# A change to a kernel

A Trainium2 kernel in raw Bass for eight cores. Each change is traced through the code before it is run; then its result is given, and at the end why.

## The inputs

From the reference program:

~~~python
kernel_name = 'mk_adj_preln_d1_adj_r2_3d3795'
_drawn_inputs = setup_inputs
def setup_inputs(seed: int=0):
    np.random.seed(seed)
    _w = jnp.asarray
    def _rec_inputs():
        import jax
        import jax.numpy as jnp
        _gk = jax.random.key(seed)
        x = -1.394e-06 + 0.9999 * jax.random.normal(jax.random.fold_in(_gk, 1), (8192, 256), jnp.float32)
        _a = jax.random.bernoulli(jax.random.fold_in(_gk, 2), 0.000488281, (8192, 8192))
        _a = jnp.logical_or(_a, jnp.swapaxes(_a, -1, -2))
        _a = jnp.logical_or(_a, jnp.eye(8192, dtype=bool))
        adj = _a.astype(jnp.int32)
        return (x, adj)
    x, adj = _rec_inputs()
    def _L0_gnn_setup():
        import jax, jax.numpy as jnp
        import numpy as np
        N = 4096
        IN_F = 256
        OUT_F = 256
        ALPHA = 0.2
        NEG_BIG = -9000000000000000.0
        key = jax.random.key(seed)
        k1, k2, k3, k4 = jax.random.split(key, 4)
        adjacency = jax.random.randint(k1, (N, N), 0, 2, dtype=jnp.int32)
        features = jax.random.normal(k2, (N, IN_F), dtype=jnp.float32)
        W = jax.random.normal(k3, (IN_F, OUT_F), dtype=jnp.float32) * (1.0 / np.sqrt(IN_F))
        attn = jax.random.normal(k4, (2 * OUT_F, 1), dtype=jnp.float32) * 0.05
        return {'adjacency': adjacency, 'features': features, 'W': W, 'attn': attn}
    _L0_gnn_all = _L0_gnn_setup()
    _L0_gnn_in = {k: v for k, v in _L0_gnn_all.items() if k in ('W', 'attn')}
    del _L0_gnn_all
    return {'x': x, 'adj': adj, 'L0_gnn_W': _L0_gnn_in['W'], 'L0_gnn_attn': _L0_gnn_in['attn']}
def setup_inputs(seed=0):
    import zlib
    import numpy as np
    out = dict(_drawn_inputs(seed))
    spreads = {}
    factors = {}
    for name, (base, spread) in spreads.items():
        noise = np.random.default_rng([zlib.crc32(name.encode()), seed]).standard_normal(out[name].shape)
        drawn = base * np.exp(spread * noise) if base else spread * noise
        out[name] = jnp.asarray(drawn.astype(out[name].dtype))
    for name, factor in factors.items():
        out[name] = (out[name] * factor).astype(out[name].dtype)
    return out
~~~

## The kernel

This version passes the check below. Parts that the changes do not touch are left out, as marked.

~~~python
import math
from contextlib import ExitStack
import numpy as np
import concourse.bass as bass
import concourse.mybir as mybir
FP32 = mybir.dt.float32
FP16 = mybir.dt.float16
BF16 = mybir.dt.bfloat16
I32 = mybir.dt.int32
ALU = mybir.AluOpType
ACT = mybir.ActivationFunctionType
AX = mybir.AxisListType
CORES = 8
PART = 128
N, F, O = 8192, 256, 256
ROWS = N // CORES
OWN = ROWS // PART
TILES = N // PART
GROUP = OWN
GROUPS = TILES // GROUP
KC = F // PART
PAIR = 2
PAIRS = TILES // PAIR
SLOPE = 0.2
LN_EPS = 1e-5
MASKED = 9e15
WEIGHT_SCALE = 64.0
VALUE_SCALE = 1024.0
SCORE_MOST = 5.9
SCORE_LEAST = -7.7
RDEN_MOST = 1.0
EDGE = 2.0 ** 96
REST_BITS = 13
X_RING, ADJ_RING, MASK_RING, WORD_RING, VALUE_RING = 2, 4, 6, 8, 3
MASK_LEAD = 4
HELD, HELD_BEFORE, HELD_BEFORE_FIRST = 5, 1, 3
BY_ACT = (2, 5) + (4,) * (GROUPS - 2)
ACT_OUTS = 4
NORM_STEPS = 2
PACK_STEPS = 3
WARM_FIRST, WARM_SECOND, WARM_THIRD = 12, 14, 8
CHUNK = 1024
CHUNKS = N // CHUNK
FOURS = TILES // 4
def build_program(nc):
    x_dram = nc.dram_tensor("x_nodes", [GROUPS, PART, GROUP, F], FP32, kind="ExternalInput").ap()
    adj_dram = nc.dram_tensor("adj_columns", [PAIRS, PART, PAIR, ROWS], I32, kind="ExternalInput").ap()
    adj_row_dram = nc.dram_tensor("adj_rows", [OWN, PART, N], I32, kind="ExternalInput").ap()
    w_dram = nc.dram_tensor("w_rows", [PART, KC, O], FP32, kind="ExternalInput").ap()
    score_dram = nc.dram_tensor("w_columns_attn", [PART, KC * F + 2 * KC], FP32, kind="ExternalInput").ap()
    out_dram = nc.dram_tensor("out_rows", [OWN, PART, O], FP32, kind="ExternalOutput").ap()
    s2_dram = nc.dram_tensor("s2_row", [TILES, PART], FP32, kind="Internal").ap()
    ctx = ExitStack()
    with ctx:
        def sb(name, shape, dt):
            return ctx.enter_context(nc.sbuf_tensor(name, shape, dt))
        def sem(name):
            return ctx.enter_context(nc.semaphore(name))
        ident = sb("ident", [PART, PART], FP32)
        ones = sb("ones", [PART, PART], FP32)
        neg_half = sb("neg_half", [PART, GROUP], FP32)
        ln_weight = sb("ln_weight", [PART, 1], FP32)
        ln_value = sb("ln_value", [PART, 1], FP32)
        w_sb = sb("w_sb", [PART, KC, O], FP32)
        score_sb = sb("score_sb", [PART, KC * F + 2 * KC], FP32)
        wT_sb = score_sb[:, 0:KC * F].rearrange("p (c f) -> p c f", c=KC)
        attn_col = score_sb[:, KC * F:].rearrange("p (c a) -> p c a", c=KC)
        wa_bc = sb("wa_bc", [PART, 2, F], FP32)
        x_own = sb("x_own", [PART, GROUP, F], FP32)
        stats = sb("stats", [PART, TILES, 6], FP32)
        mean_var = sb("mean_var", [PART, TILES, 2], FP32)
        sum_sq = sb("sum_sq", [PART, TILES], FP32)
        act_out = sb("act_out", [PART, ACT_OUTS, F], BF16)
        neg_mean = sb("neg_mean", [PART, TILES], FP32)
        var_eps = sb("var_eps", [PART, TILES], FP32)
        rstd = sb("rstd", [PART, TILES], FP32)
        raw_s2 = sb("raw_s2", [PART, TILES], FP32)
        s2_all = sb("s2_all", [PART, TILES], FP32)
        u_all = sb("u_all", [PART, TILES], FP32)
# ... lines 80 to 82 left out
        value_scale = sb("value_scale", [PART, TILES], FP32)
        raw_s1 = sb("raw_s1", [PART, OWN], FP32)
        s1_own = sb("s1_own", [PART, OWN], FP32)
        r_own = sb("r_own", [PART, OWN], FP32)
# ... lines 87 to 105 left out
        WORDS = {"x": X_RING * GROUP * F, "centred": 2 * GROUP * F, "adj": ADJ_RING * PAIR * ROWS,
                 "mask": MASK_RING * ROWS // 2, "word": WORD_RING * ROWS,
                 "value": VALUE_RING * GROUP * (F + 2)}
        GENERAL = TILES * F + 2 * N + 4 * CHUNK + 2 * 4 * PART
# ... lines 110 to 114 left out
        def part_of(name):
            return arena[:, start[name]:start[name] + WORDS[name]]
        x_ring = part_of("x").rearrange("p (b k f) -> p b k f", b=X_RING, k=GROUP)
# ... lines 118 to 123 left out
        HIGH, REST = 0, 1
        at = 0
        g_feat = arena[:, 0:TILES * F].rearrange("p (t f) -> p t f", t=TILES)
# ... lines 127 to 136 left out
        def high_half(words):
            return words.bitcast(FP16).rearrange("p (t two) -> p t two", two=2)[:, :, 1]
        def rest_half(words):
            return words.bitcast(FP16).rearrange("p (t two) -> p t two", two=2)[:, :, 0]
        acc = [ctx.enter_context(nc.psum_tensor(f"acc{t}", [PART, 512], FP32)) for t in range(OWN)]
        ps_r = [acc[0], acc[OWN // 2]]
        ps_wa = [acc[2][:, 0:F], acc[3][:, 0:F]]
# ... lines 144 to 146 left out
        attn_loaded = sem("attn_loaded")
        x_first = [sem(f"x_first{i}") for i in range(GROUP // 2)]
        x_loaded = [sem(f"x_loaded{i}") for i in range(X_RING)]
        adj_loaded = [sem(f"adj_loaded{i}") for i in range(ADJ_RING)]
        wa_done = sem("wa_done")
        wa_ready = sem("wa_ready")
# ... lines 153 to 159 left out
        centred_ready = sem("centred_ready")
        s1_dotted = sem("s1_dotted")
        s2_dotted = sem("s2_dotted")
# ... lines 163 to 193 left out
        g_x_loaded = sem("g_x_loaded")
# ... lines 195 to 219 left out
        def x_tile(j):
            return x_own[:, j, :] if j < GROUP else x_ring[:, (j // GROUP - 1) % X_RING, j % GROUP, :]
        def group_of(n):
            return slice(n * GROUP, (n + 1) * GROUP)
        def load_flag(eng):
            eng.wait_ge(over_ready, 1)
            return eng.value_load(over_any[0:1, 0:1], min_val=0, max_val=1)
        def in_general(eng, flag, hinted, general):
            eng.wait_ge(out_stored, 16 * OWN)
            name = f"general_{eng.engine.value}"
            eng.br_eq(flag, 0, on_true=name + "_end", on_false=name).branch_hint(hinted, "LikelyTaken")
            with nc.body(name, valid_engines=[eng.engine]):
                general()
                eng.br(name + "_end")
            nc.switch_bb(name + "_end")
        def act_measured(n):
            return sum(BY_ACT[:n])
        PARTS = ((0, GROUP // 2), (GROUP // 2, GROUP)) + tuple((n * GROUP, (n + 1) * GROUP) for n in range(1, GROUPS))
        PART_STARTS = {first: p for p, (first, _) in enumerate(PARTS)}
        def tiles_of(p):
            return slice(*PARTS[p])
        def last_part(n):
            return n + 1
        def chain_before(n):
            return n * NORM_STEPS + (n + 1 if n else 0) * PACK_STEPS
        def chain_normed(p):
            return p * PACK_STEPS + max(p, 1) * NORM_STEPS
        FIRST_STEPS = (GROUP - BY_ACT[0]) // 2
        VALUES_IN = ((0, 1), (2,), (3,), (4,), (5,), (6,), (7,), ())
        HIGHS_IN = ((0, 1, 2), (3,), (4,), (5,), (6,), (7,), (), ())
        ACT_MEASURED_IN = (((), (3,), (4,), (), (), (), (), ()),) \
            + (((0,), (1,), (2,), (3,), (), (), (), ()),) * (GROUPS - 1)
        MEASURED_IN = (((), (), (5,), (6, 7), (), (), (), ()),) \
            + (((4,), (5,), (6,), (7,), (), (), (), ()),) * (GROUPS - 1)
        OWN_DOTTED_BEFORE, OWN_DOTTED_AT = (4, 5), (6, 7)
        SCORED_AT, PACK_AT = 1, 2
        CENTRED_IN = ((), (), (), (0, 1), (2, 3), (4, 5), (6, 7), ())
        DOTTED_IN = ((), (), (), (), (0, 1), (2, 3), (4, 5), (6, 7))
        block = ctx.enter_context(nc.Block())
        @block.sync
        def _(sync):
            def load_x(n):
                if n - X_RING >= 1:
                    sync.wait_ge(centred_ready, (n - X_RING + 1) * GROUP)
                sync.dma_start(x_ring[:, (n - 1) % X_RING, :, :], x_dram[n]).then_inc(x_loaded[(n - 1) % X_RING], 16)
            def load_adj(m):
                if m >= ADJ_RING:
                    sync.wait_ge(mask_ready, (m - ADJ_RING + 1) * PAIR)
                sync.dma_start(adj_ring[:, m % ADJ_RING, :, :], adj_dram[m]).then_inc(adj_loaded[m % ADJ_RING], 16)
            for i in range(GROUP // 2):
                sync.dma_start(x_own[:, 2 * i:2 * i + 2, :], x_dram[0][:, 2 * i:2 * i + 2, :]).then_inc(x_first[i], 16)
            sync.dma_start(score_sb[:, :], score_dram).then_inc(attn_loaded, 16)
            load_x(1)
            load_adj(0)
            sync.dma_start(w_sb[:, :, :], w_dram).then_inc(w_loaded, 16)
            per_group = GROUP // PAIR
            for m in range(1, PAIRS):
                if m == PAIRS // 2:
                    hinted = sync.mark_branch_hint_location()
                load_adj(m)
                if m % per_group == 1 and 2 <= m // per_group + 1 < GROUPS:
                    load_x(m // per_group + 1)
            for t in range(OWN):
                if t == OWN - 1:
                    flag = load_flag(sync)
                sync.wait_ge(out_ready, t + 1)
                sync.dma_start(out_dram[t], out_rows[:, t, :]).then_inc(out_stored, 16)
            def general():
                for n in range(GROUPS):
                    sync.dma_start(g_feat[:, group_of(n), :], x_dram[n]).then_inc(g_x_loaded, 16)
                sync.wait_ge(g_s2T_ready, 1)
                sync.dma_start(s2_dram, s2T[:, :]).then_inc(g_s2_stored, 16)
                sync.wait_ge(g_s2_stored, 16)
                s2_row = s2_dram.rearrange("(one t) p -> one (t p)", one=1)
                sync.dma_start(g_s2, s2_row.to_broadcast([PART, N])).then_inc(g_s2_loaded, 16)
                for t in range(OWN):
                    for c in range(CHUNKS):
                        n = CHUNKS * t + c
                        if n:
                            sync.wait_ge(g_adj_read, n)
                        sync.dma_start(g_adj, adj_row_dram[t][:, c * CHUNK:(c + 1) * CHUNK]).then_inc(g_adj_loaded, 16)
                    sync.wait_ge(g_out_ready, t + 1)
                    sync.dma_start(out_dram[t], out_rows[:, 0, :]).then_inc(g_out_stored, 16)
                    sync.wait_ge(g_out_stored, 16 * t + 16)
            in_general(sync, flag, hinted, general)
        @block.gpsimd
        def _(pool):
# ... lines 307 to 319 left out
        def _(act):
            def make_mask(j):
                m = j // PAIR
                if j % PAIR == 0:
                    act.wait_ge(adj_loaded[m % ADJ_RING], 16 * (m // ADJ_RING + 1))
                if j >= MASK_RING:
                    act.wait_ge(word_ready, j - MASK_RING + 1)
                nc.scalar.activation(mask[:, j % MASK_RING, :], adj_ring[:, m % ADJ_RING, j % PAIR, :], ACT.Relu,
                                     scale=EDGE).then_inc(mask_ready, 1)
            def mean_by_act(n, k):
                if n == 0:
                    act.wait_ge(x_first[k // 2], 16)
                elif k == 0:
                    act.wait_ge(x_loaded[(n - 1) % X_RING], 16 * ((n - 1) // X_RING + 1))
                j, count = n * GROUP + k, act_measured(n) + k
                if count >= ACT_OUTS:
                    act.wait_ge(act_squares_ready, count - ACT_OUTS + 1)
                nc.scalar.activation(act_out[:, count % ACT_OUTS, :], x_tile(j), ACT.Copy, scale=-1.0 / F,
                                     accum_out=neg_mean[:, j:j + 1]).then_inc(act_mean_ready, 1)
            def squares_by_act(n, k):
                j, count = n * GROUP + k, act_measured(n) + k
                act.wait_ge(act_mean_ready, count + 1)
                nc.scalar.activation(act_out[:, count % ACT_OUTS, :], x_tile(j), ACT.Square, bias=neg_mean[:, j:j + 1],
                                     accum_out=sum_sq[:, j:j + 1]).then_inc(act_squares_ready, 1)
            def centre(n, k):
                if k < BY_ACT[n]:
                    act.wait_ge(act_mean_ready, act_measured(n) + k + 1)
                elif n == 0:
                    act.wait_ge(mean_ready, (k - BY_ACT[0]) // 2 + 1)
                elif k == BY_ACT[n]:
                    act.wait_ge(mean_ready, FIRST_STEPS + n)
                if n >= 2 and k == 0:
                    act.wait_ge(value_ready, (n - 1) * GROUP)
                j = n * GROUP + k
                nc.scalar.activation(centred[:, n % 2, k, :], x_tile(j), ACT.Relu, bias=neg_mean[:, j:j + 1]) \
                    .then_inc(centred_ready, 1)
            def exps(p):
                act.wait_ge(s2_ready, p + 1)
                nc.scalar.activation(u_all[:, tiles_of(p)], s2_all[:, tiles_of(p)], ACT.Exp,
                                     bias=ln_weight[:, 0:1], scale=1.0 - SLOPE).then_inc(exp_ready, 1)
                nc.scalar.activation(d_all[:, tiles_of(p)], s2_all[:, tiles_of(p)], ACT.Exp,
                                     bias=ln_value[:, 0:1], scale=SLOPE).then_inc(exp_ready, 1)
            def value_high(n, k):
                j = n * GROUP + k
                if j in PART_STARTS:
                    act.wait_ge(scale_ready, PART_STARTS[j] + 1)
                if n >= VALUE_RING:
                    act.wait_ge(word_used, j - VALUE_RING * GROUP + 1)
                nc.scalar.activation(values[:, n % VALUE_RING, k, HIGH, 0:F], centred[:, n % 2, k, :], ACT.Copy,
                                     scale=value_scale[:, j:j + 1]).then_inc(high_ready, 1)
            def keep_wa(a):
                act.wait_ge(wa_done, a + 1)
                nc.scalar.activation(wa_bc[:, a, :], ps_wa[a], ACT.Copy).then_inc(wa_ready, 1)
            def keep_r(half):
                rows = slice(half * ROWS // 2, (half + 1) * ROWS // 2)
                act.wait_ge(r_spread, half + 1)
                nc.scalar.activation(r_bc[:, rows], ps_r[half][:, :], ACT.Copy).then_inc(r_ready, 1)
            for k in range(BY_ACT[0]):
                mean_by_act(0, k)
            for k in range(BY_ACT[0]):
                squares_by_act(0, k)
            for k in range(GROUP):
                centre(0, k)
                if k == 5:
                    keep_wa(0)
            keep_wa(1)
            measured_before = BY_ACT[1] - sum(len(tiles) for tiles in ACT_MEASURED_IN[0])
            for k in range(measured_before):
                mean_by_act(1, k)
            for k in range(measured_before):
                squares_by_act(1, k)
            act.wait_ge(const_ready, 6)
            act.wait_ge(s1_ready, 1)
            nc.scalar.activation(r_own[:, :], s1_own[:, :], ACT.Exp, bias=ln_weight[:, 0:1], scale=SLOPE - 1.0) \
                .then_inc(r_exp_ready, 1)
            make_mask(0)
            exps(0)
            keep_r(0)
            value_high(0, 0)
            keep_r(1)
            value_high(0, 1)
            make_mask(1)
            for k in HIGHS_IN[0][2:]:
                value_high(0, k)
            for j in range(2, MASK_LEAD):
                make_mask(j)
            for g in range(GROUPS):
                n = g + 1
                if g == GROUPS // 2:
                    hinted = act.mark_branch_hint_location()
                for k in range(GROUP):
                    j = g * GROUP + k
                    if g == 0 and k == SCORED_AT:
                        exps(1)
                    if n < GROUPS:
                        for i in ACT_MEASURED_IN[g][k]:
                            mean_by_act(n, i)
                    for i in HIGHS_IN[k]:
# ... lines 418 to 428 left out
            def mean_of(t):
                act.wait_ge(rden_ready, t + 1)
                if t >= 2:
                    act.wait_ge(mean_T_done, t - 1)
                nc.scalar.activation(mean_rows[:, t % 2, :], acc[t][:, 0:F], ACT.Copy, scale=rden[:, t:t + 1]) \
                    .then_inc(mean_rows_ready, 1)
            def elu_neg(t):
                act.wait_ge(h_done, t + 1)
                if t >= 2:
                    act.wait_ge(out_ready, t - 1)
                nc.scalar.activation(neg_part[:, t % 2, :], acc[t][:, F:F + O], ACT.Relu, scale=-1.0) \
                    .then_inc(neg_ready, 1)
            def elu_exp(t):
                act.wait_ge(neg_ready, t + 1)
                nc.scalar.activation(exp_part[:, t % 2, :], neg_part[:, t % 2, :], ACT.Exp, scale=-1.0) \
                    .then_inc(exp_part_ready, 1)
            for t in range(OWN + 1):
                if t < OWN:
                    mean_of(t)
                if t > 0:
                    elu_neg(t - 1)
                    elu_exp(t - 1)
            flag = load_flag(act)
            def general():
                act.wait_ge(g_x_loaded, 16 * GROUPS)
                act.wait_ge(g_shift_ready, 1)
                for j in range(TILES):
                    last = nc.scalar.activation(g_feat[:, j, :], g_feat[:, j, :], ACT.Relu, bias=shift[:, j:j + 1],
                                                scale=rstd[:, j:j + 1])
                last.then_inc(g_feat_ready, 1)
                for t in range(OWN):
                    act.wait_ge(g_max_ready, t + 1)
                    nc.scalar.activation(g_score, g_score, ACT.Exp, bias=neg_max[:, 1:2], accum_out=g_den[:, 0:1]) \
                        .then_inc(g_w_ready, 1)
                    act.wait_ge(g_h_done, t + 1)
                    nc.scalar.activation(neg_part[:, 0, :], acc[3][:, 0:O], ACT.Relu, scale=-1.0) \
                        .then_inc(g_neg_ready, 1)
                    act.wait_ge(g_neg_ready, t + 1)
                    nc.scalar.activation(exp_part[:, 0, :], neg_part[:, 0, :], ACT.Exp, scale=-1.0) \
                        .then_inc(g_exp_ready, 1)
            in_general(act, flag, hinted, general)
        @block.vector
        def _(dve):
            def measure(n, k):
                j = n * GROUP + k
                if n == 0 and k % 2 == 0:
                    dve.wait_ge(x_first[k // 2], 16)
                if n > 0 and k == BY_ACT[n]:
                    dve.wait_ge(x_loaded[(n - 1) % X_RING], 16 * ((n - 1) // X_RING + 1))
                nc.vector.bn_stats(stats[:, j, :], x_tile(j)).then_inc(stats_done, 1)
            def means(first, end, step):
                groups_begun = (end - 1) // GROUP + 1
                dve.wait_ge(stats_done, end - act_measured(groups_begun))
                for j in range(first, end):
                    last = nc.vector.bn_aggr(mean_var[:, j, :], stats[:, j, :])
                last.then_inc(aggregated, 1)
                dve.wait_ge(aggregated, step + 1)
                nc.vector.tensor_scalar(neg_mean[:, first:end], mean_var[:, first:end, 0], -1.0, None, ALU.mult) \
                    .then_inc(mean_ready, 1)
            def means_of_group(n):
                means(n * GROUP + BY_ACT[n], (n + 1) * GROUP, FIRST_STEPS + n - 1)
            def norm_step(n, i):
                g = group_of(n)
                act_tiles = slice(n * GROUP, n * GROUP + BY_ACT[n])
                dve_tiles = slice(n * GROUP + BY_ACT[n], (n + 1) * GROUP)
                if i == 0:
                    dve.wait_ge(act_squares_ready, act_measured(n + 1))
                elif i == 1:
                    dve.wait_ge(aggregated, FIRST_STEPS + n)
                else:
                    dve.wait_ge(chain_step, chain_before(n) + i)
                if i == 0:
                    op = nc.vector.tensor_scalar(var_eps[:, act_tiles], sum_sq[:, act_tiles], 1.0 / F, LN_EPS,
                                                 ALU.mult, ALU.add)
                elif i == 1:
                    op = nc.vector.tensor_scalar(var_eps[:, dve_tiles], mean_var[:, dve_tiles, 1], LN_EPS, None,
                                                 ALU.add)
                op.then_inc(chain_step, 1)
            def dot(n, k, a, raw, dotted, place):
                j = n * GROUP + k
                dve.wait_ge(centred_ready, j + 1)
                nc.vector.scalar_tensor_tensor(out=dot_out[:, place, :], in0=centred[:, n % 2, k, :], scalar=1.0,
                                               in1=wa_bc[:, a, :], op0=ALU.mult, op1=ALU.mult,
                                               accum_out=raw[:, j:j + 1]).then_inc(dotted, 1)
            def dot_s2(n, k):
                if n == 0:
                    dve.wait_ge(s1_dotted, k + 1)
                else:
                    dve.wait_ge(s2_dotted, (n - 1) * GROUP + k + 1)
                dot(n, k, 1, raw_s2, s2_dotted, k)
            def finish_s2(p):
                dve.wait_ge(s2_dotted, PARTS[p][1])
                dve.wait_ge(rstd_ready, max(p, 1))
                nc.vector.tensor_tensor(s2_all[:, tiles_of(p)], raw_s2[:, tiles_of(p)], rstd[:, tiles_of(p)],
                                        ALU.mult).then_inc(s2_ready, 1)
            def cut(high, whole):
                return nc.vector.tensor_scalar(high.bitcast(I32), whole.bitcast(I32), REST_BITS, REST_BITS,
                                               ALU.logical_shift_right, ALU.logical_shift_left)
            def pack(p):
                tiles = tiles_of(p)
                n, k = PARTS[p][0] // GROUP, PARTS[p][0] % GROUP
                column = values[:, n % VALUE_RING, k:k + PARTS[p][1] - PARTS[p][0], :, F]
                dve.wait_ge(exp_ready, 2 * p + 2)
                cut(u_high[:, tiles], u_all[:, tiles]).then_inc(chain_step, 1)
                nc.vector.tensor_tensor(value_scale[:, tiles], rstd[:, tiles], d_all[:, tiles], ALU.mult) \
                    .then_inc(scale_ready, 1)
                if n >= VALUE_RING:
                    dve.wait_ge(word_used, (n - VALUE_RING + 1) * GROUP)
                nc.vector.tensor_copy(column[:, :, HIGH], d_all[:, tiles]).then_inc(chain_step, 1)
                dve.wait_ge(chain_step, chain_normed(p) + 1)
                nc.vector.tensor_copy(high_half(u_word[:, tiles]), u_high[:, tiles]).then_inc(u_word_ready, 1)
                nc.vector.tensor_tensor(rest_half(u_word[:, tiles]), u_all[:, tiles], u_high[:, tiles], ALU.subtract) \
                    .then_inc(u_word_ready, 1)
# ... lines 542 to 544 left out
            def value_rest(n, k):
                j = n * GROUP + k
                if j in PART_STARTS:
                    dve.wait_ge(chain_step, chain_normed(PART_STARTS[j]) + PACK_STEPS)
                dve.wait_ge(high_ready, j + 1)
                nc.vector.scalar_tensor_tensor(out=values[:, n % VALUE_RING, k, REST, 0:F],
                                               in0=centred[:, n % 2, k, :], scalar=value_scale[:, j:j + 1],
                                               in1=values[:, n % VALUE_RING, k, HIGH, 0:F],
                                               op0=ALU.mult, op1=ALU.subtract).then_inc(value_ready, 1)
            def weigh(j, rows=slice(0, ROWS), ready=word_ready):
                if j in PART_STARTS:
                    dve.wait_ge(u_word_ready, 2 * PART_STARTS[j] + 2)
                dve.wait_ge(mask_ready, j + 1)
                if j >= WORD_RING:
                    dve.wait_ge(word_used, j - WORD_RING + 1)
                nc.vector.scalar_tensor_tensor(out=word[:, j % WORD_RING, rows], in0=r_bc[:, rows],
                                               scalar=u_word[:, j:j + 1], in1=mask[:, j % MASK_RING, rows],
                                               op0=ALU.max, op1=ALU.min).then_inc(ready, 1)
            def dot_s1(k):
                if k == 0:
                    dve.wait_ge(wa_ready, 1)
                dot(0, k, 0, raw_s1, s1_dotted, k)
            for i in range(FIRST_STEPS):
                first = BY_ACT[0] + 2 * i
                measure(0, first)
                measure(0, first + 1)
                if i > 0:
                    means(first - 2, first, i - 1)
            means(GROUP - 2, GROUP, FIRST_STEPS - 1)
            for i in range(NORM_STEPS):
                norm_step(0, i)
            for k in range(GROUP):
                dot_s1(k)
            dve.wait_ge(s1_dotted, GROUP)
            dve.wait_ge(rstd_ready, 1)
            nc.vector.tensor_tensor(s1_own[:, :], raw_s1[:, :], rstd[:, 0:OWN], ALU.mult).then_inc(s1_ready, 1)
            dve.wait_ge(wa_ready, 2)
            dot_s2(0, 0)
            dot_s2(0, 1)
            dve.wait_ge(r_exp_ready, 1)
            cut(r_high[:, :], r_own[:, :]).then_inc(r_high_ready, 1)
            dot_s2(0, 2)
            dve.wait_ge(r_high_ready, 1)
            nc.vector.tensor_copy(high_half(r_word[:, :]), r_high[:, :]).then_inc(r_word_ready, 1)
            nc.vector.tensor_tensor(rest_half(r_word[:, :]), r_own[:, :], r_high[:, :], ALU.subtract) \
                .then_inc(r_word_ready, 1)
# ... lines 591 to 595 left out
            def last_scores(n):
                for i in DOTTED_IN[GROUP - 1]:
                    dot_s2(n, i)
                finish_s2(last_part(n))
            for g in range(GROUPS):
                n = g + 1
                more = n < GROUPS
# ... lines 603 to 637 left out
            def denominator(t):
                dve.wait_ge(row_summed, t + 1)
                nc.vector.reciprocal(rden[:, t:t + 1], acc[t][:, F:F + 1]).then_inc(rden_ready, 1)
            def keep_T(t):
                dve.wait_ge(mean_T_done, t + 1)
                if t >= 2:
                    dve.wait_ge(h_done, t - 1)
                nc.vector.tensor_copy(mean_T[:, t % 2, :], acc[t][:, 0:KC * PART]).then_inc(mean_T_ready, 1)
            def add_x(t):
                dve.wait_ge(neg_ready, t + 1)
                nc.vector.scalar_tensor_tensor(out=x_plus[:, t % 2, :], in0=acc[t][:, F:F + O], scalar=0.0,
                                               in1=x_own[:, t, :], op0=ALU.max, op1=ALU.add).then_inc(x_plus_ready, 1)
            def finish_rows(t):
                dve.wait_ge(x_plus_ready, t + 1)
                dve.wait_ge(exp_part_ready, t + 1)
                nc.vector.scalar_tensor_tensor(out=out_rows[:, t, :], in0=exp_part[:, t % 2, :], scalar=-1.0,
                                               in1=x_plus[:, t % 2, :], op0=ALU.add, op1=ALU.add).then_inc(out_ready, 1)
            def check_scores():
                nc.vector.tensor_reduce(extremes[:, 0:1], s2_all[:, :], op=ALU.max, axis=AX.X).then_inc(check_step, 1)
                nc.vector.tensor_reduce(extremes[:, 1:2], s2_all[:, :], op=ALU.min, axis=AX.X).then_inc(check_step, 1)
                nc.vector.tensor_reduce(extremes[:, 2:3], s1_own[:, :], op=ALU.min, axis=AX.X).then_inc(check_step, 1)
                dve.wait_ge(check_step, 3)
                for i, limit, op in ((0, SCORE_MOST, ALU.is_le), (1, SCORE_LEAST, ALU.is_ge),
                                     (2, -SCORE_MOST, ALU.is_ge)):
                    nc.vector.tensor_scalar(within[:, i:i + 1], extremes[:, i:i + 1], limit, None, op) \
                        .then_inc(check_step, 1)
            def check_rows():
                dve.wait_ge(rden_ready, OWN)
                nc.vector.tensor_reduce(extremes[:, 3:4], rden[:, :], op=ALU.max, axis=AX.X).then_inc(check_step, 1)
                dve.wait_ge(check_step, 7)
                nc.vector.tensor_scalar(within[:, 3:4], extremes[:, 3:4], RDEN_MOST, None, ALU.is_le) \
                    .then_inc(check_step, 1)
                dve.wait_ge(check_step, 8)
                nc.vector.tensor_reduce(all_within[:, :], within[:, :], op=ALU.min, axis=AX.X).then_inc(within_ready, 1)
            dve.wait_ge(s2_ready, len(PARTS))
            check_scores()
            for t in range(OWN):
# ... lines 675 to 690 left out
            def general():
                nc.vector.tensor_tensor(shift[:, :], neg_mean[:, :], rstd[:, :], ALU.mult).then_inc(g_shift_ready, 1)
                dve.wait_ge(g_s2T_done, 1)
                nc.vector.tensor_copy(s2T[:, :], acc[1][0:TILES, 0:PART]).then_inc(g_s2T_ready, 1)
                dve.wait_ge(g_s2_loaded, 16)
                def scores(t, c):
                    n = CHUNKS * t + c
                    columns = slice(c * CHUNK, (c + 1) * CHUNK)
                    dve.wait_ge(g_adj_loaded, 16 * n + 16)
                    if n:
                        dve.wait_ge(g_step, 3 * n)
                    if c == 0 and t > 0:
                        dve.wait_ge(g_summed, FOURS * t)
                    nc.vector.tensor_scalar(g_edge, g_adj, 0.0, 0.5, ALU.is_gt, ALU.subtract).then_inc(g_adj_read, 1)
                    nc.vector.tensor_scalar(g_raw, g_s2[:, columns], s1_own[:, t:t + 1], None, ALU.add) \
                        .then_inc(g_step, 1)
                    dve.wait_ge(g_step, 3 * n + 1)
                    nc.vector.scalar_tensor_tensor(out=g_leaky, in0=g_raw, scalar=SLOPE, in1=g_raw, op0=ALU.mult,
                                                   op1=ALU.max).then_inc(g_step, 1)
                    dve.wait_ge(g_step, 3 * n + 2)
                    dve.wait_ge(g_adj_read, n + 1)
                    nc.vector.scalar_tensor_tensor(out=g_score[:, columns], in0=g_edge, scalar=2 * MASKED, in1=g_leaky,
                                                   op0=ALU.mult, op1=ALU.min).then_inc(g_step, 1)
                for t in range(OWN):
                    for c in range(CHUNKS):
                        scores(t, c)
                    dve.wait_ge(g_step, 3 * CHUNKS * (t + 1))
                    nc.vector.tensor_reduce(neg_max[:, 0:1], g_score, op=ALU.max, axis=AX.X).then_inc(g_top_ready, 1)
                    dve.wait_ge(g_top_ready, t + 1)
                    nc.vector.tensor_scalar(neg_max[:, 1:2], neg_max[:, 0:1], -1.0, None, ALU.mult) \
                        .then_inc(g_max_ready, 1)
                    for q in range(FOURS):
                        dve.wait_ge(g_wT_done, FOURS * t + q + 1)
                        if FOURS * t + q >= 2:
                            dve.wait_ge(g_summed, FOURS * t + q - 1)
                        nc.vector.tensor_copy(g_wT[:, q % 2, :], acc[1 + q % 2][:, :]).then_inc(g_wT_ready, 1)
                    dve.wait_ge(g_w_ready, t + 1)
                    nc.vector.reciprocal(g_den[:, 1:2], g_den[:, 0:1]).then_inc(g_rden_ready, 1)
                    dve.wait_ge(g_rden_ready, t + 1)
                    dve.wait_ge(g_summed, FOURS * (t + 1))
                    nc.vector.tensor_scalar(mean_rows[:, 0, :], acc[0][:, 0:F], g_den[:, 1:2], None, ALU.mult) \
                        .then_inc(g_mean_ready, 1)
                    dve.wait_ge(g_meanT_done, t + 1)
                    nc.vector.tensor_copy(mean_T[:, 0, :], acc[3][:, 0:KC * PART]).then_inc(g_meanT_ready, 1)
                    dve.wait_ge(g_neg_ready, t + 1)
                    nc.vector.scalar_tensor_tensor(out=x_plus[:, 0, :], in0=acc[3][:, 0:O], scalar=0.0,
                                                   in1=x_own[:, t, :], op0=ALU.max, op1=ALU.add).then_inc(g_xp_ready, 1)
                    dve.wait_ge(g_xp_ready, t + 1)
                    dve.wait_ge(g_exp_ready, t + 1)
                    if t > 0:
                        dve.wait_ge(g_out_stored, 16 * t)
                    nc.vector.scalar_tensor_tensor(out=out_rows[:, 0, :], in0=exp_part[:, 0, :], scalar=-1.0,
                                                   in1=x_plus[:, 0, :], op0=ALU.add, op1=ALU.add) \
                        .then_inc(g_out_ready, 1)
            in_general(dve, flag, hinted, general)
        @block.tensor
        def _(pe):
            def keep_clock_up(n):
                for _ in range(n):
                    nc.tensor.matmul(acc[OWN - 1][:, 0:PART], ones[:, :], ones[:, :], start=True, stop=True)
            pe.wait_ge(const_ready, 1)
            keep_clock_up(WARM_FIRST)
            pe.wait_ge(attn_loaded, 16)
            for a in range(2):
                for c in range(KC):
                    last = nc.tensor.matmul(ps_wa[a],
                                            attn_col[:, c, a:a + 1].to_broadcast([PART, PART]), wT_sb[:, c, :],
                                            start=(c == 0), stop=(c == KC - 1))
                last.then_inc(wa_done, 1)
            keep_clock_up(WARM_SECOND)
            pe.wait_ge(const_ready, 6)
# ... lines 762 to 799 left out
            def transpose_means(t):
                pe.wait_ge(mean_rows_ready, t + 1)
                for c in range(KC):
                    last = nc.tensor.transpose(acc[t][:, c * PART:(c + 1) * PART],
                                               mean_rows[:, t % 2, c * PART:(c + 1) * PART], ident[:, :])
                last.then_inc(mean_T_done, 1)
            def apply_w(t):
                if t == 0:
                    pe.wait_ge(w_loaded, 16)
                pe.wait_ge(mean_T_ready, t + 1)
                for c in range(KC):
                    last = nc.tensor.matmul(acc[t][:, F:F + O], mean_T[:, t % 2, c * PART:(c + 1) * PART],
                                            w_sb[:, c, :], start=(c == 0), stop=(c == KC - 1))
                last.then_inc(h_done, 1)
            def add_held(t, first, end):
                for j in range(TILES - HELD + first, TILES - HELD + end):
                    if t == 0:
                        pe.wait_ge(word_ready, j + 1)
                        pe.wait_ge(value_ready, j + 1)
                    last = add(j, t)
                if end == HELD:
                    last.then_inc(row_summed, 1)
# ... lines 822 to 834 left out
            def general():
                nc.tensor.transpose(acc[1][0:TILES, 0:PART], s2_all[:, :], ident[:, :]).then_inc(g_s2T_done, 1)
                pe.wait_ge(g_s2T_ready, 1)
                pe.wait_ge(g_feat_ready, 1)
                def transpose_w(t, q):
                    if FOURS * t + q >= 2:
                        pe.wait_ge(g_wT_ready, FOURS * t + q - 1)
                    for j in range(4):
                        at = (4 * q + j) * PART
                        last = nc.tensor.transpose(acc[1 + q % 2][:, j * PART:(j + 1) * PART], g_score[:, at:at + PART],
                                                   ident[:, :])
                    last.then_inc(g_wT_done, 1)
                for t in range(OWN):
                    pe.wait_ge(g_w_ready, t + 1)
                    if t > 0:
                        pe.wait_ge(g_mean_ready, t)
                    transpose_w(t, 0)
                    for q in range(FOURS):
                        if q + 1 < FOURS:
                            transpose_w(t, q + 1)
                        pe.wait_ge(g_wT_ready, FOURS * t + q + 1)
                        for j in range(4):
                            node = 4 * q + j
                            last = nc.tensor.matmul(acc[0][:, 0:F], g_wT[:, q % 2, j * PART:(j + 1) * PART],
                                                    g_feat[:, node, :], start=(node == 0), stop=(node == TILES - 1))
                        last.then_inc(g_summed, 1)
                    pe.wait_ge(g_mean_ready, t + 1)
                    if t > 0:
                        pe.wait_ge(g_out_ready, t)
                    for c in range(KC):
                        last = nc.tensor.transpose(acc[3][:, c * PART:(c + 1) * PART],
                                                   mean_rows[:, 0, c * PART:(c + 1) * PART], ident[:, :])
                    last.then_inc(g_meanT_done, 1)
                    pe.wait_ge(g_meanT_ready, t + 1)
                    for c in range(KC):
                        last = nc.tensor.matmul(acc[3][:, 0:O], mean_T[:, 0, c * PART:(c + 1) * PART], w_sb[:, c, :],
                                                start=(c == 0), stop=(c == KC - 1))
                    last.then_inc(g_h_done, 1)
            in_general(pe, flag, hinted, general)
def kernel(x, adj, L0_gnn_W, L0_gnn_attn):
    import concourse.bacc as bacc
    from concourse.bass_utils import run_bass_kernel_spmd
    x, adj = np.asarray(x), np.asarray(adj)
    w, attn = np.asarray(L0_gnn_W), np.asarray(L0_gnn_attn)
    w_rows = np.ascontiguousarray(w.reshape(KC, PART, O).transpose(1, 0, 2))
    w_columns = w.T.reshape(KC, PART, F).transpose(1, 0, 2).reshape(PART, KC * F)
    attn_columns = attn.reshape(2, KC, PART).transpose(2, 1, 0).reshape(PART, 2 * KC)
    w_columns_attn = np.ascontiguousarray(np.concatenate([w_columns, attn_columns], axis=1))
    in_maps = []
    for core in range(CORES):
        own = slice(core * ROWS, (core + 1) * ROWS)
        nodes = np.roll(np.arange(N), -core * ROWS)
        adj_own = adj[own][:, nodes]
        in_maps.append({
            "x_nodes": np.ascontiguousarray(x[nodes].reshape(GROUPS, GROUP, PART, F).transpose(0, 2, 1, 3)),
            "adj_columns": np.ascontiguousarray(adj_own.T.reshape(PAIRS, PAIR, PART, ROWS).transpose(0, 2, 1, 3)),
            "adj_rows": np.ascontiguousarray(adj_own.reshape(OWN, PART, N)),
            "w_rows": w_rows, "w_columns_attn": w_columns_attn,
        })
    nc = bacc.Bacc("TRN2", target_bir_lowering=False, num_devices=CORES)
    build_program(nc)
    res = run_bass_kernel_spmd(nc, in_maps, core_ids=list(range(CORES)))
    return np.concatenate([res.results[core]["out_rows"].reshape(ROWS, O) for core in range(CORES)])
~~~

## The check

Each version is built for the chip and then run in the instruction-level simulator with its race detector on. The run must end, and the outputs must be finite and agree with the reference within bounds. A version can fail by a data race, a semaphore race, a deadlock, NaN or inf, wrong values, a read of memory that it has not written, or a refusal by the build. The simulator fills memory that was never written with NaN and refuses most reads of bytes that still belong to an earlier tile.

## Change 1, to the kernel above

~~~diff
--- before.py
+++ after.py
@@ -38,12 +38,13 @@
 ACT_OUTS = 4
 NORM_STEPS = 2
 PACK_STEPS = 3
-WARM_FIRST, WARM_SECOND, WARM_THIRD = 12, 14, 8
+WARM_FIRST, WARM_SECOND, WARM_THIRD = 20, 12, 6
 CHUNK = 1024
 CHUNKS = N // CHUNK
 FOURS = TILES // 4
 def build_program(nc):
-    x_dram = nc.dram_tensor("x_nodes", [GROUPS, PART, GROUP, F], FP32, kind="ExternalInput").ap()
+    x_own_dram = nc.dram_tensor("x_own_pairs", [GROUP // 2, PART, 2, F], FP32, kind="ExternalInput").ap()
+    x_dram = nc.dram_tensor("x_nodes", [GROUPS - 1, PART, GROUP, F], FP32, kind="ExternalInput").ap()
     adj_dram = nc.dram_tensor("adj_columns", [PAIRS, PART, PAIR, ROWS], I32, kind="ExternalInput").ap()
     adj_row_dram = nc.dram_tensor("adj_rows", [OWN, PART, N], I32, kind="ExternalInput").ap()
     w_dram = nc.dram_tensor("w_rows", [PART, KC, O], FP32, kind="ExternalInput").ap()
@@ -65,7 +66,7 @@
         score_sb = sb("score_sb", [PART, KC * F + 2 * KC], FP32)
         wT_sb = score_sb[:, 0:KC * F].rearrange("p (c f) -> p c f", c=KC)
         attn_col = score_sb[:, KC * F:].rearrange("p (c a) -> p c a", c=KC)
-        wa_bc = sb("wa_bc", [PART, 2, F], FP32)
+        wa_bc = sb("wa_bc", [PART, F], FP32)
         x_own = sb("x_own", [PART, GROUP, F], FP32)
         stats = sb("stats", [PART, TILES, 6], FP32)
         mean_var = sb("mean_var", [PART, TILES, 2], FP32)
@@ -247,7 +248,7 @@
         FIRST_STEPS = (GROUP - BY_ACT[0]) // 2
         VALUES_IN = ((0, 1), (2,), (3,), (4,), (5,), (6,), (7,), ())
         HIGHS_IN = ((0, 1, 2), (3,), (4,), (5,), (6,), (7,), (), ())
-        ACT_MEASURED_IN = (((), (3,), (4,), (), (), (), (), ()),) \
+        ACT_MEASURED_IN = (((0, 1), (2, 3), (4,), (), (), (), (), ()),) \
             + (((0,), (1,), (2,), (3,), (), (), (), ()),) * (GROUPS - 1)
         MEASURED_IN = (((), (), (5,), (6, 7), (), (), (), ()),) \
             + (((4,), (5,), (6,), (7,), (), (), (), ()),) * (GROUPS - 1)
@@ -261,19 +262,19 @@
             def load_x(n):
                 if n - X_RING >= 1:
                     sync.wait_ge(centred_ready, (n - X_RING + 1) * GROUP)
-                sync.dma_start(x_ring[:, (n - 1) % X_RING, :, :], x_dram[n]).then_inc(x_loaded[(n - 1) % X_RING], 16)
+                sync.dma_start(x_ring[:, (n - 1) % X_RING, :, :], x_dram[n - 1]).then_inc(x_loaded[(n - 1) % X_RING], 16)
             def load_adj(m):
                 if m >= ADJ_RING:
                     sync.wait_ge(mask_ready, (m - ADJ_RING + 1) * PAIR)
                 sync.dma_start(adj_ring[:, m % ADJ_RING, :, :], adj_dram[m]).then_inc(adj_loaded[m % ADJ_RING], 16)
-            for i in range(GROUP // 2):
-                sync.dma_start(x_own[:, 2 * i:2 * i + 2, :], x_dram[0][:, 2 * i:2 * i + 2, :]).then_inc(x_first[i], 16)
-            sync.dma_start(score_sb[:, :], score_dram).then_inc(attn_loaded, 16)
+            for i in range(2):
+                sync.dma_start(x_own[:, 2 * i:2 * i + 2, :], x_own_dram[i]).then_inc(x_first[i], 16)
+            load_adj(0)
             load_x(1)
-            load_adj(0)
+            load_adj(1)
             sync.dma_start(w_sb[:, :, :], w_dram).then_inc(w_loaded, 16)
             per_group = GROUP // PAIR
-            for m in range(1, PAIRS):
+            for m in range(2, PAIRS):
                 if m == PAIRS // 2:
                     hinted = sync.mark_branch_hint_location()
                 load_adj(m)
@@ -285,8 +286,10 @@
                 sync.wait_ge(out_ready, t + 1)
                 sync.dma_start(out_dram[t], out_rows[:, t, :]).then_inc(out_stored, 16)
             def general():
-                for n in range(GROUPS):
-                    sync.dma_start(g_feat[:, group_of(n), :], x_dram[n]).then_inc(g_x_loaded, 16)
+                for i in range(GROUP // 2):
+                    sync.dma_start(g_feat[:, 2 * i:2 * i + 2, :], x_own_dram[i]).then_inc(g_x_loaded, 16)
+                for n in range(1, GROUPS):
+                    sync.dma_start(g_feat[:, group_of(n), :], x_dram[n - 1]).then_inc(g_x_loaded, 16)
                 sync.wait_ge(g_s2T_ready, 1)
                 sync.dma_start(s2_dram, s2T[:, :]).then_inc(g_s2_stored, 16)
                 sync.wait_ge(g_s2_stored, 16)
@@ -367,32 +370,28 @@
                     act.wait_ge(word_used, j - VALUE_RING * GROUP + 1)
                 nc.scalar.activation(values[:, n % VALUE_RING, k, HIGH, 0:F], centred[:, n % 2, k, :], ACT.Copy,
                                      scale=value_scale[:, j:j + 1]).then_inc(high_ready, 1)
-            def keep_wa(a):
-                act.wait_ge(wa_done, a + 1)
-                nc.scalar.activation(wa_bc[:, a, :], ps_wa[a], ACT.Copy).then_inc(wa_ready, 1)
+            def keep_wa():
+                act.wait_ge(wa_done, 2)
+                nc.scalar.activation(wa_bc[:, :], ps_wa[1], ACT.Copy).then_inc(wa_ready, 1)
             def keep_r(half):
                 rows = slice(half * ROWS // 2, (half + 1) * ROWS // 2)
                 act.wait_ge(r_spread, half + 1)
                 nc.scalar.activation(r_bc[:, rows], ps_r[half][:, :], ACT.Copy).then_inc(r_ready, 1)
+            act.dma_start(score_sb[:, :], score_dram).then_inc(attn_loaded, 16)
+            for i in range(2, GROUP // 2):
+                act.dma_start(x_own[:, 2 * i:2 * i + 2, :], x_own_dram[i]).then_inc(x_first[i], 16)
             for k in range(BY_ACT[0]):
                 mean_by_act(0, k)
             for k in range(BY_ACT[0]):
                 squares_by_act(0, k)
             for k in range(GROUP):
                 centre(0, k)
-                if k == 5:
-                    keep_wa(0)
-            keep_wa(1)
-            measured_before = BY_ACT[1] - sum(len(tiles) for tiles in ACT_MEASURED_IN[0])
-            for k in range(measured_before):
-                mean_by_act(1, k)
-            for k in range(measured_before):
-                squares_by_act(1, k)
+            keep_wa()
+            make_mask(0)
             act.wait_ge(const_ready, 6)
             act.wait_ge(s1_ready, 1)
             nc.scalar.activation(r_own[:, :], s1_own[:, :], ACT.Exp, bias=ln_weight[:, 0:1], scale=SLOPE - 1.0) \
                 .then_inc(r_exp_ready, 1)
-            make_mask(0)
             exps(0)
             keep_r(0)
             value_high(0, 0)
@@ -450,7 +449,7 @@
                     elu_exp(t - 1)
             flag = load_flag(act)
             def general():
-                act.wait_ge(g_x_loaded, 16 * GROUPS)
+                act.wait_ge(g_x_loaded, 16 * (GROUPS - 1 + GROUP // 2))
                 act.wait_ge(g_shift_ready, 1)
                 for j in range(TILES):
                     last = nc.scalar.activation(g_feat[:, j, :], g_feat[:, j, :], ACT.Relu, bias=shift[:, j:j + 1],
@@ -504,18 +503,21 @@
                     op = nc.vector.tensor_scalar(var_eps[:, dve_tiles], mean_var[:, dve_tiles, 1], LN_EPS, None,
                                                  ALU.add)
                 op.then_inc(chain_step, 1)
-            def dot(n, k, a, raw, dotted, place):
+            def dot(n, k, wa, raw, dotted, place):
                 j = n * GROUP + k
                 dve.wait_ge(centred_ready, j + 1)
                 nc.vector.scalar_tensor_tensor(out=dot_out[:, place, :], in0=centred[:, n % 2, k, :], scalar=1.0,
-                                               in1=wa_bc[:, a, :], op0=ALU.mult, op1=ALU.mult,
+                                               in1=wa, op0=ALU.mult, op1=ALU.mult,
                                                accum_out=raw[:, j:j + 1]).then_inc(dotted, 1)
             def dot_s2(n, k):
                 if n == 0:
                     dve.wait_ge(s1_dotted, k + 1)
                 else:
                     dve.wait_ge(s2_dotted, (n - 1) * GROUP + k + 1)
-                dot(n, k, 1, raw_s2, s2_dotted, k)
+                kept = n > 0 or k not in range(OWN_DOTTED_AT[0])
+                if kept:
+                    dve.wait_ge(wa_ready, 1)
+                dot(n, k, wa_bc[:, :] if kept else ps_wa[1], raw_s2, s2_dotted, k)
             def finish_s2(p):
                 dve.wait_ge(s2_dotted, PARTS[p][1])
                 dve.wait_ge(rstd_ready, max(p, 1))
@@ -562,8 +564,8 @@
                                                op0=ALU.max, op1=ALU.min).then_inc(ready, 1)
             def dot_s1(k):
                 if k == 0:
-                    dve.wait_ge(wa_ready, 1)
-                dot(0, k, 0, raw_s1, s1_dotted, k)
+                    dve.wait_ge(wa_done, 1)
+                dot(0, k, ps_wa[0], raw_s1, s1_dotted, k)
             for i in range(FIRST_STEPS):
                 first = BY_ACT[0] + 2 * i
                 measure(0, first)
@@ -578,7 +580,7 @@
             dve.wait_ge(s1_dotted, GROUP)
             dve.wait_ge(rstd_ready, 1)
             nc.vector.tensor_tensor(s1_own[:, :], raw_s1[:, :], rstd[:, 0:OWN], ALU.mult).then_inc(s1_ready, 1)
-            dve.wait_ge(wa_ready, 2)
+            dve.wait_ge(wa_done, 2)
             dot_s2(0, 0)
             dot_s2(0, 1)
             dve.wait_ge(r_exp_ready, 1)
@@ -886,7 +888,8 @@
         nodes = np.roll(np.arange(N), -core * ROWS)
         adj_own = adj[own][:, nodes]
         in_maps.append({
-            "x_nodes": np.ascontiguousarray(x[nodes].reshape(GROUPS, GROUP, PART, F).transpose(0, 2, 1, 3)),
+            "x_own_pairs": np.ascontiguousarray(x[own].reshape(GROUP // 2, 2, PART, F).transpose(0, 2, 1, 3)),
+            "x_nodes": np.ascontiguousarray(x[nodes[ROWS:]].reshape(GROUPS - 1, GROUP, PART, F).transpose(0, 2, 1, 3)),
             "adj_columns": np.ascontiguousarray(adj_own.T.reshape(PAIRS, PAIR, PART, ROWS).transpose(0, 2, 1, 3)),
             "adj_rows": np.ascontiguousarray(adj_own.reshape(OWN, PART, N)),
             "w_rows": w_rows, "w_columns_attn": w_columns_attn,
~~~

### Trace

1. The hunks, in diff order.
 - `WARM_*` becomes 20, 12, 6: PE dummy matmuls into `acc[7]`.
 - New DRAM input `x_own_pairs` [4,128,2,256]; `x_nodes` shrinks to 7 groups.
 - `wa_bc` shrinks from [128,2,256] to [128,256].
 - `ACT_MEASURED_IN[0]` becomes (0,1),(2,3),(4).
 - `load_x` indexes `x_dram[n - 1]`.
 - Sync start: two own pairs, adj 0, x 1, adj 1, W; loop from m = 2.
 - Sync `general`: 4 + 7 feature loads.
 - ACT: one `keep_wa()` waiting `wa_done` 2; two DMA kinds issued from ACT; pre-measuring removed; `make_mask(0)` moved earlier; general wait count changed.
 - DVE: `dot` takes an operand; `dot_s1` reads `ps_wa[0]` (`acc[2]`); `dot_s2(0, 0..5)` reads `ps_wa[1]` (`acc[3]`); other s2 dots use `wa_bc` after `wa_ready` 1; the two waits become `wa_done` 1 and 2.
 - Host: arrays split to match.

2. Host data. `nodes` is `arange` rolled by -core*1024, so its first 1024 entries are the `own` rows. `x[own].reshape(4, 2, PART, F).transpose(0, 2, 1, 3)` gives pair i, partition p, member b = own tile 2i+b, as `x_own[:, 2i:2i+2, :]` expects. `x[nodes[ROWS:]]` has 7168 rows = 7*8*128; old group n is new n-1. n = 1 reads index 0, n = 7 reads 6. In bounds and equal.

3. Own loads. i = 0, 1 come from SP, i = 2, 3 from ACT, each incrementing its own `x_first[i]` by 16. DVE `measure(0, k)` waits at even k = 2, 4, 6 on `x_first[1..3]`; ACT means of k = 0, 1 wait on `x_first[0]`. `centre(0, k)` for k = 2..7 waits `mean_ready` 1, 1, 2, 2, 3, 3, which follows the DVE reads that waited for the load. `attn_loaded` still gets 16 before PE reads `score_sb`. Closed.

4. Does the SP loop still cover everything? m = 0 and 1 are explicit, 2..31 in the loop. The old m = 1 trip tested `2 <= 1`, so no x load was lost. m = 4 waits `mask_ready` 2, m = 5 waits 4 and then issues `load_x(2)`. ACT makes masks 0..3 before its group loop, needing only adj 0 and 1. m = 31 waits 56. No cycle here.

5. ACT measuring of group 1. `BY_ACT[1]` is 5, and tiles 0..4 are all listed, so `measured_before` would be 0 and dropping the block loses none. At k = 0: counts 2 and 3; count 3 < 4 needs no wait. Count 4 waits `act_squares_ready` 1, count 5 waits 2, both supplied by group 0. Count 6 waits 3, which needs the squares of (1,0). The loop lines placing the squares are left out; tile 4 stays at k = 2 as before. The first mean waits `x_loaded[0]` 16, issued early by SP. `centre(1, 0)` is listed at k = 3, after all five means. Nothing printed fails.

6. `make_mask(0)` now precedes the `const_ready` 6 wait. It reads `adj_ring` slot 0 after `adj_loaded[0]` 16 and uses immediate scale `EDGE`; it does not read `ln_weight`. Its word-ring wait applies only from j = 8 or `MASK_RING` = 6. Closed.

7. New DVE operands. `scalar_tensor_tensor` takes in0 `centred` (SBUF) and in1 a [128,256] FP32 PSUM slice. The Trainium skill's PSUM page allows one tensor input from PSUM; only one is. Both are 2-D, 256 wide. Scalar is immediate. Legal.

8. Does PE write `acc[2]` while DVE reads it? `dot_s1` waits `wa_done` 1, incremented by the last a = 0 matmul; the a = 1 matmuls use `acc[3]`, warming uses `acc[7]`, and `ps_r` is `acc[0]` and `acc[4]`. The DVE finishes all s1 dots (`s1_dotted` 8) before producing `s1_own`, hence before `r_word_ready`. Printed lines show no PE write overlapping this.

9. When is `acc[3]` overwritten? `add` is only partly shown. Aggregation uses words and values: `weigh(0)` waits `mask_ready` 1, and ACT issues `make_mask(0)` after `keep_wa`. `value_rest(0, 0)` waits `high_ready` 1, again behind `keep_wa` on strict-FIFO ACT. That orders the copy before accumulation. Placement of dots 4 and 5 against `weigh(0)` is in left-out lines; this is undecided. Dots 6 and 7 use the SBUF copy behind `wa_ready` 1. All printed waits on `wa_ready` now ask for 1, matching its single increment.

10. Who else accesses `acc[3]` while DVE reads it? ACT does: `act.wait_ge(wa_done, 2)` then `ACT.Copy` from `ps_wa[1]`, following `centre(0, 7)`. DVE: `dve.wait_ge(wa_done, 2)`, then `dot_s2(0, 0)` with `centred_ready` 1 and `s1_dotted` 1. Does a DVE wait cover the copy? `s1_dotted` 8 requires `centred_ready` 8, which is reached at `centre(0, 7)`, before `keep_wa` runs. `rstd_ready` 1 precedes nothing in the copy. `wa_ready` is waited only when `kept`, false for k = 0..5. In the other direction, `keep_wa` waits only `wa_done`.

11. So from the second `wa_done` onward the ACT read and DVE dots 0 and 1 of one bank, all four quadrants, are unordered. `dve.wait_ge(r_exp_ready, 1)` comes only after dots 0 and 1; it would order dot 2 onward, as `r_exp_ready` follows the copy in ACT's queue. The Trainium skill's PSUM page counts ScalarE-read against VectorE-read on one bank and quadrant as a collision with wrong data. If `wa_done` 2 arrives late, both engines are released by the same increment. With it early, the copy starts while DVE still has `dot_s1(7)` and `s1_own` to do, so overlap may be missed in time, but not by an order. By contrast, `add_x` waits `neg_ready` although it reads no `neg_part`, which keeps exactly such a pair apart.

12. General path. Loads number 4 + 7 = 11, and ACT waits 16*(8-1+4) = 176 = 16*11. The slices cover tiles 0..7, then 8..63. Closed.

13. Weighing. Indices, counts and ring waits hold where printed. The one fault is the unordered pair on `acc[3]`: `keep_wa` against `dot_s2(0, 0)` and `(0, 1)`. It is a possible rather than certain overlap, and both are reads, so a checker that needs a write or an actual overlap would let it through. The forecast is a PSUM bank conflict, with substantial room for a pass.

Verdict before the run: it fails with a data race (chance of passing: 42 in 100).

### Result

The version failed with a data race.

~~~text
PsumBankConflict: PSUM bank conflict (core 0): DVE READ(acc3) and the earlier Activation READ(acc3) both use PSUM bank 3, partitions 0-31, and nothing orders them: the earlier instruction is Activation instruction #16 and engine DVE is only synchronized with Activation instructions through #15.
Prior Instruction I-380 : ACT Activation wait:S[wa_done]>=2 out=[dt.float32@wa_bc_set:[[256, 128], [1, 256]]] in=[dt.float32@acc3_set:[[512, 128], [1, 256]], 0, 1, 0] func=ActivationFunctionType.Copy  update:S[wa_ready]++1
Current Instruction I-1142 : DVE TensorScalarPtr wait:S[centred_ready]>=1 out=[dt.bfloat16@dot_out_set:[[2048, 128], [1, 256]], dt.float32@raw_s2_set:[[64, 128], [1, 1]]] in=[dt.float32@arena_set+4096:[[37888, 128], [1, 256]], 1, dt.float32@acc3_set:[[512, 128], [1, 256]]] op0=AluOpType.mult reverse0=False op1=AluOpType.mult reverse1=False apply_transpose=False is_tensor_scalar_addr=False is_scalar_tensor_tensor=True is_tensor_tensor_scan=False negate_second_output=False  update:S[s2_dotted]++1
~~~

## Trying a fix

Steps 10 and 11 found this. I-380 is the copy in `keep_wa` and I-1142 is `dot_s2(0, 0)`, both on `acc3`. Activation #15 is, by the message, the last one DVE is synchronized with. `wa_ready` 1 can be made to precede dots 0 and 1; waiting in `keep_wa` for all six dots would deadlock through `r_exp_ready`.

~~~diff
--- before.py
+++ after.py
@@ -581,5 +581,5 @@
             dve.wait_ge(rstd_ready, 1)
             nc.vector.tensor_tensor(s1_own[:, :], raw_s1[:, :], rstd[:, 0:OWN], ALU.mult).then_inc(s1_ready, 1)
-            dve.wait_ge(wa_done, 2)
+            dve.wait_ge(wa_ready, 1)
             dot_s2(0, 0)
             dot_s2(0, 1)
~~~

The copy raises `wa_ready` once and itself waits `wa_done` 2, so the new wait orders both the PE writes and the ACT read before every DVE read of `acc[3]`. No cycle arises: `s1_dotted` 8 already needs `centre(0, 7)`, and `keep_wa` then needs only PE. The remaining risk is that dots 4 and 5, placed in left-out lines, meet the accumulation into `acc[3]`. Their name `OWN_DOTTED_BEFORE` makes an early place likely, so a pass is expected. Chance of passing: 86 in 100.

The patched version passed the check.

The run confirms that `wa_ready` 1 before `dot_s2(0, 0)` orders the two reads of `acc[3]`; the patched version was not run on a chip. It cures the fault. It gives up the overlap of the copy with dots 0 and 1: they wait for the copy again, as before change 1, and dots 0 to 5 read from PSUM what `wa_bc` already holds. The s1 dots still need only `wa_done` 1. The forecast guessed at left-out lines for dots 4 and 5; the run reported no conflict there.

## Why change 1 failed

The deciding rule, from the run's message and the Trainium skill's PSUM page, is that two engines that access one bank and quadrant at once collide even when both only read, so a wait has to order them. Before the change, DVE took both products from the SBUF copies behind `wa_ready`, so only ACT read those banks in this phase. By that page a chip that overlaps the reads raises `PSUM_COLLISION`, ends with status 1004 and mostly returns wrong data to the readers (not run).

The trace in hindsight. Steps 10 and 11 decided the case, and they hold.

Step 13's doubt, "a checker that needs a write or an actual overlap would let it through", does not apply to this checker: it reported READ against READ on missing order alone.

Step 6 is false where "Its word-ring wait applies only from j = 8 or `MASK_RING` = 6": `make_mask` has `if j >= MASK_RING`, so the wait starts at j = 6.

Step 9 left dots 4 and 5 undecided on left-out lines. The patched version still reads `ps_wa[1]` in both and passed, so the check found no conflict between them and the accumulation into `acc[3]`. Steps 5 and 8 rested partly on left-out lines too; the patched version keeps those parts and passed, for the simulator only.

To carry over. When an operand moves from an SBUF copy back to the PSUM bank it was copied from, check that a wait orders the new reader, where it touches the same quadrants, against the engine making the copy, reads against reads included; a shared wait on the producer does not do that.
